# A change to a kernel

A Trainium2 kernel in Tile for eight cores. Each change is traced through the code before it is run; then its result is given, and at the end why.

## The reference

~~~python
import numpy as np
import jax
import jax.numpy as jnp
def _softmax(x, axis=-1):
    return jax.nn.softmax(x, axis=axis)
def _gelu(x):
    return jax.nn.gelu(x, approximate=True)
def _silu(x):
    return jax.nn.silu(x)
def _sigmoid(x):
    return jax.nn.sigmoid(x)
def _layernorm(x, axis=-1, eps=1e-05):
    m = jnp.mean(x, axis=axis, keepdims=True)
    v = jnp.var(x, axis=axis, keepdims=True)
    return (x - m) / jnp.sqrt(v + eps)
def _scatter_add(tgt, idx, src, axis=0):
    return tgt.at[idx].add(src)
def _segment_sum(src, seg, n):
    return jax.ops.segment_sum(src, seg, n)
kernel_name = 'mk_sandwich_d1_jaxref_r4_2d3a0d'
def setup_float32(seed: int=0):
    np.random.seed(seed)
    _w = jnp.asarray
    def _L0_attn_setup():
        import jax, jax.numpy as jnp
        import numpy as np
        D_MODEL = 512
        NHEAD = 16
        HEAD_DIM = D_MODEL // NHEAD
        B, L = (4, 1024)
        LN_EPS = 1e-05
        def _decay_lambda(beta):
            tiny = jnp.finfo(jnp.float32).tiny
            return jnp.clip(1.0 - jnp.power(2.0, -beta), tiny, 1.0 - 1e-09)
        def _retention_scan(v, lam):
            v_t = jnp.moveaxis(v, 1, 0)
            lam_b = lam[None, :, None]
            def step(state, vt):
                state = lam_b * state + vt
                return (state, state)
            init = jnp.zeros_like(v_t[0])
            _, out = jax.lax.scan(step, init, v_t)
            return jnp.moveaxis(out, 0, 1)
        def _layernorm(y, gamma, beta):
            mu = jnp.mean(y, axis=-1, keepdims=True)
            var = jnp.mean(jnp.square(y - mu), axis=-1, keepdims=True)
            return (y - mu) * jax.lax.rsqrt(var + LN_EPS) * gamma + beta
        key = jax.random.key(0)
        ks = jax.random.split(key, 8)
        s = 1.0 / np.sqrt(D_MODEL)
        x = jax.random.normal(ks[0], (B, L, D_MODEL), dtype=jnp.float32)
        Wq = jax.random.uniform(ks[1], (D_MODEL, D_MODEL), jnp.float32, -s, s)
        Wv = jax.random.uniform(ks[2], (D_MODEL, D_MODEL), jnp.float32, -s, s)
        Wo = jax.random.uniform(ks[3], (D_MODEL, D_MODEL), jnp.float32, -s, s)
        Wg = jax.random.uniform(ks[4], (D_MODEL, D_MODEL), jnp.float32, -s, s)
        ln_gamma = jnp.ones((D_MODEL,), jnp.float32)
        ln_beta = jnp.zeros((D_MODEL,), jnp.float32)
        beta = 5.0 + 1.0 * (jnp.arange(NHEAD, dtype=jnp.float32) / float(NHEAD))
        return {'x': x, 'Wq': Wq, 'Wv': Wv, 'Wo': Wo, 'Wg': Wg, 'ln_gamma': ln_gamma, 'ln_beta': ln_beta, 'beta': beta}
    _L0_attn_in = _L0_attn_setup()
    def _L0_ffn_setup():
        import jax, jax.numpy as jnp
        import numpy as np
        B, S, H, I = (1, 64, 512, 1536)
        def _quantized_matmul(x, w, scale):
            wq = w.astype(jnp.float8_e4m3fn).astype(x.dtype)
            y = jnp.einsum('bsi,io->bso', x, wq)
            return y * scale
        key = jax.random.key(0)
        ks = jax.random.split(key, 7)
        return {'x': jax.random.normal(ks[0], (B, S, H), dtype=jnp.float32), 'gate_w': jax.random.normal(ks[1], (H, I), dtype=jnp.float32) * 0.02, 'up_w': jax.random.normal(ks[2], (H, I), dtype=jnp.float32) * 0.02, 'down_w': jax.random.normal(ks[3], (I, H), dtype=jnp.float32) * 0.02, 'gate_scale': jax.random.uniform(ks[4], (I,), dtype=jnp.float32, minval=0.5, maxval=1.5), 'up_scale': jax.random.uniform(ks[5], (I,), dtype=jnp.float32, minval=0.5, maxval=1.5), 'down_scale': jax.random.uniform(ks[6], (H,), dtype=jnp.float32, minval=0.5, maxval=1.5)}
    _L0_ffn_in = _L0_ffn_setup()
    _d = {'L0_attn_x': _L0_attn_in['x'], 'L0_attn_Wq': _L0_attn_in['Wq'], 'L0_attn_Wv': _L0_attn_in['Wv'], 'L0_attn_Wo': _L0_attn_in['Wo'], 'L0_attn_Wg': _L0_attn_in['Wg'], 'L0_attn_ln_gamma': _L0_attn_in['ln_gamma'], 'L0_attn_ln_beta': _L0_attn_in['ln_beta'], 'L0_attn_beta': _L0_attn_in['beta'], 'L0_ffn_gate_w': _L0_ffn_in['gate_w'], 'L0_ffn_up_w': _L0_ffn_in['up_w'], 'L0_ffn_down_w': _L0_ffn_in['down_w'], 'L0_ffn_gate_scale': _L0_ffn_in['gate_scale'], 'L0_ffn_up_scale': _L0_ffn_in['up_scale'], 'L0_ffn_down_scale': _L0_ffn_in['down_scale']}
    _x0 = _d['L0_attn_x']
    _d['L0_attn_x'] = jax.random.normal(jax.random.fold_in(jax.random.key(0), 1), (4, 1024, 512), dtype=_x0.dtype)
    del _x0
    return _d
def reference_float32(L0_attn_x, L0_attn_Wq, L0_attn_Wv, L0_attn_Wo, L0_attn_Wg, L0_attn_ln_gamma, L0_attn_ln_beta, L0_attn_beta, L0_ffn_gate_w, L0_ffn_up_w, L0_ffn_down_w, L0_ffn_gate_scale, L0_ffn_up_scale, L0_ffn_down_scale):
    def _L0_attn_ref(x, Wq, Wv, Wo, Wg, ln_gamma, ln_beta, beta):
        import jax, jax.numpy as jnp
        import numpy as np
        D_MODEL = 512
        NHEAD = 16
        HEAD_DIM = D_MODEL // NHEAD
        B, L = (4, 1024)
        LN_EPS = 1e-05
        def _decay_lambda(beta):
            tiny = jnp.finfo(jnp.float32).tiny
            return jnp.clip(1.0 - jnp.power(2.0, -beta), tiny, 1.0 - 1e-09)
        def _retention_scan(v, lam):
            v_t = jnp.moveaxis(v, 1, 0)
            lam_b = lam[None, :, None]
            def step(state, vt):
                state = lam_b * state + vt
                return (state, state)
            init = jnp.zeros_like(v_t[0])
            _, out = jax.lax.scan(step, init, v_t)
            return jnp.moveaxis(out, 0, 1)
        def _layernorm(y, gamma, beta):
            mu = jnp.mean(y, axis=-1, keepdims=True)
            var = jnp.mean(jnp.square(y - mu), axis=-1, keepdims=True)
            return (y - mu) * jax.lax.rsqrt(var + LN_EPS) * gamma + beta
        Bsz, Ls, D = x.shape
        lam = _decay_lambda(beta)
        q = (x @ Wq.T).reshape(Bsz, Ls, NHEAD, HEAD_DIM)
        v = (x @ Wv.T).reshape(Bsz, Ls, NHEAD, HEAD_DIM)
        ret = _retention_scan(v, lam)
        out = (q * ret).reshape(Bsz, Ls, D)
        out = _layernorm(out, ln_gamma, ln_beta)
        g = jax.nn.silu(x @ Wg.T)
        out = out * g
        return out @ Wo.T
    def _L0_ffn_ref(x, gate_w, up_w, down_w, gate_scale, up_scale, down_scale):
        import jax, jax.numpy as jnp
        import numpy as np
        B, S, H, I = (1, 64, 512, 1536)
        def _quantized_matmul(x, w, scale):
            wq = w.astype(jnp.float8_e4m3fn).astype(x.dtype)
            y = jnp.einsum('bsi,io->bso', x, wq)
            return y * scale
        gate = jax.nn.silu(_quantized_matmul(x, gate_w, gate_scale))
        up = _quantized_matmul(x, up_w, up_scale)
        fuse = gate * up
        return _quantized_matmul(fuse, down_w, down_scale)
    x = L0_attn_x
    x = x + _layernorm(_L0_attn_ref(_layernorm(x, axis=-1), L0_attn_Wq, L0_attn_Wv, L0_attn_Wo, L0_attn_Wg, L0_attn_ln_gamma, L0_attn_ln_beta, L0_attn_beta), axis=-1)
    x = x + _layernorm(_L0_ffn_ref(_layernorm(x, axis=-1), L0_ffn_gate_w, L0_ffn_up_w, L0_ffn_down_w, L0_ffn_gate_scale, L0_ffn_up_scale, L0_ffn_down_scale), axis=-1)
    return x
def setup_inputs():
    return {k: jnp.asarray(v).astype(jnp.bfloat16) for k, v in setup_float32(0).items()}
def reference(**inputs):
    out = reference_float32(**{k: v.astype(jnp.float32) for k, v in inputs.items()})
    return jax.tree.map(lambda v: v.astype(jnp.bfloat16), out)
~~~

## The kernel

This version passes the check below. Parts that the changes do not touch are left out, as marked.

~~~python
import numpy as np
from concourse import mybir
from concourse.libnrt import (
    PhysicalAddress,
    get_dma_mask_from_physical,
    logical_to_physical_core_id,
)
P = 128
D = 512
H = 16
T = 512
NT = 4
HT = 256
EPS = 1e-5
BF = mybir.dt.bfloat16
F32 = mybir.dt.float32
I32 = mybir.dt.int32
ALU = mybir.AluOpType
ACTF = mybir.ActivationFunctionType
AX = mybir.AxisListType
GROUPS = [list(range(8))]
WN = ("Wv", "Wq", "Wg", "Wo")
# ... lines 23 to 36 left out
def _target(arm, rank):
    lg = arm.logical
    phys = logical_to_physical_core_id(lg - lg % 8 + rank, arm.node_id_4, trn_type="TRN2")
    pa = PhysicalAddress.from_phys(phys, node_id=arm.node_id_4)
    return pa, get_dma_mask_from_physical(arm.pa.phys, phys)
def kernel(tc, ins, outs):
    nc = tc.nc
    V, S, G, TE = nc.vector, nc.scalar, nc.gpsimd, nc.tensor
    ET = mybir.EngineType
# ... lines 46 to 61 left out
    ):
        with tc.manual_schedule(engines={ET.Pool, ET.DVE, ET.PE, ET.Activation, ET.SP}):
            wTs = [sb.tile([P, 8, HT], BF, name=f"wT{k}") for k in range(4)]
            s0r = sb.tile([P, 4], F32, name="s0r")
            wf = [sb.tile([P, 8, 768], BF, name=f"wf{k}") for k in range(3)]
# ... lines 67 to 70 left out
            recv = [sb.tile([P, 8, D], BF, name=f"recv{j}") for j in range(NT)]
            G.memset(s0r[:], 0.0)
            own = [sb.tile([P, 2, D], BF, name=f"own{h}") for h in range(2)]
            wn = [sb.tile([P, HT], BF, name=f"wn{k}") for k in range(3)]
            wno = sb.tile([64, D], BF, name="wno")
            ids = sb.tile([P, P + 12], BF, name="ids")
            ident, qsel, expo = ids[:, 0:P], ids[:, P : P + 4], ids[:, P + 4 :].bitcast(F32)
            be16 = sb.tile([P, H], BF, name="be16")
            beta = ins["L0_attn_beta"]
            wsh = sb.tile([P, 3, 768], BF, name="wsh")
            ds_bc = sb.tile([P, HT], BF, name="ds_bc")
            rows = sb.tile([19, P], BF, name="rows")
            dgam = sb.tile([P, 4, P], BF, name="dgam")
            gb4 = sb.tile([P, D], BF, name="gb4")
            hls = [sb.tile([P, P], BF, name=f"hl{k}") for k in range(4)]
            for t in (gb4, *hls):
                G.memset(t[:], 0.0)
            def load_own(h):
                nc.sync.dma_start(
                    out=own[h][:],
                    in_=x[0, h * HT : (h + 1) * HT, :].rearrange("(j p) d -> p j d", p=P),
                )
            def load_row(k, n):
                r = ins[f"L0_{n}"][:].rearrange("(j p) -> j p", p=P)
                nc.sync.dma_start(out=rows[k : k + r.shape[0], :], in_=r)
            def load_ffn(k):
                if k < 2:
                    nc.sync.dma_start(out=wsh[:, k, :], in_=ins[f"L0_ffn_{('gate', 'up')[k]}_w"][:, :])
                else:
                    nc.sync.dma_start(
                        out=wsh[:, 2, :].rearrange("p (s f) -> p s f", s=3),
                        in_=ins["L0_ffn_down_w"][:, :].rearrange("(s p) f -> p s f", p=P),
                    )
# ... lines 104 to 116 left out
            half = sb.tile([P, 4], F32, name="half")
            V.memset(half[:], 0.5)
            mhalf = sb.tile([P, 2], F32, name="mhalf")
            V.memset(mhalf[:], -0.5)
            avg = sb.tile([P, 2], BF, name="avg")
            V.memset(avg[:, 0:1], -1.0 / D)
            V.memset(avg[:, 1:2], 1.0 / D)
            warm = sb.tile([P, D], BF, name="warm")
            V.memset(warm[:], 0.0)
            pw = pm.tile([P, D], F32, name="mm")
            for _ in range(4):
                TE.matmul(pw[:], warm[:, 0:P], warm[:], start=True, stop=True)
            xn = [sb.tile([P, 2, D], BF, name=f"xn{h}") for h in range(2)]
            xnT = [sb.tile([P, 4, HT], BF, name=f"xnT{h}") for h in range(2)]
            ret = [sb.tile([P, 4, HT], F32, name=f"ret{h}") for h in range(2)]
            p_t = [sb.tile([P, 4, HT], BF, name=f"p{h}") for h in range(2)]
            p2 = [sb.tile([P, 4, HT], BF, name="pp")] * 2
            g_t = [sb.tile([P, 4, HT], BF, name=f"g{h}") for h in range(2)]
            o_t = [sb.tile([P, 4, HT], BF, name=f"o{h}") for h in range(2)]
            tmp = [sb.tile([P, 2, D], BF, name=f"tmp{h}") for h in range(2)]
            x2 = [sb.tile([P, 2, D], BF, name=f"x2{h}") for h in range(2)]
            x2n = [sb.tile([P, 2, D], BF, name=f"x2n{h}") for h in range(2)]
            x2T = [sb.tile([P, 4, HT], BF, name=f"x2T{h}") for h in range(2)]
            fu = [sb.tile([P, 12, HT], BF, name=f"fu{h}") for h in range(2)]
            stage = [sb.tile([P, D], BF, name=f"stage{j}") for j in range(NT)]
            wt1 = [sb.tile([P, HT], BF, name=f"wt1{k}") for k in range(4)]
            vec = sb.tile([P, 19], F32, name="vec")
            def small(w, name, dt=F32):
                return wk.tile([P, w], dt, name=name)
            def power(n, src, sign):
                y = wk.tile([P, 2], F32, name="ry")
                e = half if sign > 0 else mhalf
                G.tensor_tensor(y[:, 0:n], src, e[:, 0:n], ALU.pow)
                return y
            def rsqrt_eps(n, var):
                l, y = small(2, "lnv"), small(2, "rsv")
                S.activation(l[:, 0:n], var, ACTF.Ln, bias=EPS)
                S.activation(y[:, 0:n], l[:, 0:n], ACTF.Exp, scale=-0.5)
                return y
            def wtile(k, d, m):
                return wTs[k][:, 2 * m + d // 2, (d % 2) * P : (d % 2 + 1) * P]
            def wo(m):
                return wTs[3][:, :, m * 64 : (m + 1) * 64]
# ... lines 160 to 163 left out
            ) as cc:
                sem_w, sem_s, sem_f, sem_o = cc.sems[0:4], cc.sems[4], cc.sems[5:8], cc.sems[8:]
                def gather(dst, src, sem):
                    inc = cc.remote_dma_broadcast_einops(
                        dst, src, remote_sem=sem, repeat="R p f -> S p R f"
                    )
                    cc.wait_inc(sem, inc, acquire=[dst])
                def w_transpose(k):
                    ps = pt.tile([P, 2, P], BF, name="tp")
                    for d in range(2):
                        TE.transpose(ps[:, d, :], wn[k][:, d * P : (d + 1) * P], ident)
                    S.activation(wt1[k][:], ps[:].rearrange("p a b -> p (a b)"), ACTF.Copy)
                def wo_transpose():
                    ps = pt.tile([P, 4, 64], BF, name="tp")
                    for m in range(4):
                        TE.transpose(ps[:, m, :], wno[:, m * P : (m + 1) * P], ident[0:64, 0:64])
                    S.activation(wt1[3][:], ps[:].rearrange("p m o -> p (m o)"), ACTF.Copy)
                def w_gather(k):
                    gather(wTs[k][:], wt1[k][:], sem_w[k])
                def bn(src):
                    st = small(6, "st")
                    V.bn_stats(out=st[:], in_=src)
                    return st
                def transp(ps, src, j):
                    for d in range(4):
                        TE.transpose(ps[:, d, j, :], src[:, j, d * P : (d + 1) * P], ident)
                pr = sb.tile([P, H], F32, name="pr")
                lam16 = sb.tile([P, H], F32, name="lam16")
                lnl = sb.tile([P, H], F32, name="lnl")
                lam = sb.tile([P, 4], F32, name="lam")
                wdec = sb.tile([P, NT, H], BF, name="wdec")
                mv = [wk.tile([P, 2, 2], F32, name="mv") for _ in range(2)]
                def norm(dst, src, mean, r):
                    V.tensor_scalar(dst, src, mean, r, ALU.subtract, ALU.mult)
                def aggr(h, sts):
                    for j in range(2):
                        V.bn_aggr(out=mv[h][:, j, :], in_=sts[j][:])
                    return rsqrt_eps(2, mv[h][:, :, 1])
                def norm_x(h, rs):
                    for j in range(2):
                        norm(xn[h][:, j, :], own[h][:, j, :], mv[h][:, j, 0:1], rs[:, j : j + 1])
                def x_transpose(h, a, pool=pv, name="vq"):
                    ps = pool.tile([P, 2, 2, P], BF, name=name)
                    for j in range(2):
                        for d in range(2):
                            TE.transpose(
                                ps[:, d, j, :], xn[h][:, j, (2 * a + d) * P : (2 * a + d + 1) * P], ident
                            )
                    return ps
                def x_evac(h, a, ps, on_dve=False):
                    dst, src = xnT[h][:, 2 * a : 2 * a + 2, :], ps[:].rearrange("p d j t -> p d (j t)")
                    if on_dve:
                        V.tensor_copy(dst, src)
                    else:
                        S.activation(dst, src, ACTF.Copy)
                def heat(n, w=D):
                    pw = pm.tile([P, D], F32, name="mm")
                    for _ in range(n):
                        TE.matmul(pw[:, 0:w], warm[:, 0:P], warm[:, 0:w], start=True, stop=True)
# ... lines 223 to 252 left out
                psA = pv.tile([P, 4, H], F32, name="vq")
# ... lines 254 to 259 left out
                Asb = sb.tile([P, 4, H], BF, name="Asb")
                V.tensor_copy(Asb[:], psA[:])
                x_evac(1, 0, x_transpose(1, 0, pt, "tp"))
                psS = pv.tile([P, 4, 4], F32, name="vq")
# ... lines 264 to 269 left out
                ssel = sb.tile([P, 4, 4], F32, name="ssel")
                s0w = sb.tile([P, 4], F32, name="s0w")
# ... lines 272 to 275 left out
                for arm in tc.SwitchCoreId([ET.Pool], n=256):
                    r = arm.logical % 8
                    if r % 2 == 0:
# ... lines 279 to 282 left out
                        )
                    else:
                        cc.wait_inc(sem_s, 1, acquire=[s0r[:]])
                lsel = sb.tile([P, 4, 4], F32, name="lsel")
# ... lines 287 to 291 left out
                qA = sb.tile([P, 3, 768], BF, name="qA")
                qW = [sb.tile([P, 768], BF, name=f"qW{k}") for k in range(3)]
                U16 = mybir.dt.uint16
                def quant_step(k):
                    for _ in quant_steps(k):
                        pass
                def quant_steps(k):
                    a, w = qA[:, k, :], wsh[:, k, :]
                    V.tensor_scalar(a.bitcast(U16), w.bitcast(U16), 0x7F80, None, ALU.bitwise_and)
                    yield
                    V.tensor_scalar(a, a, 2.0**-6, 24.0, ALU.max, ALU.mult)
                    yield
                scl = sb.tile([P, 3, HT], F32, name="scl")
                def scales():
                    for i in range(3):
                        S.activation(scl[:, i, :], ds_bc[:], ACTF.Copy, scale=vec[:, 12 + i : 13 + i])
                def quant_add(k):
                    G.tensor_tensor(wsh[:, k, :], wsh[:, k, :], qA[:, k, :], ALU.add)
                def quant_sub(k):
                    G.tensor_tensor(qW[k][:], wsh[:, k, :], qA[:, k, :], ALU.subtract)
                    if k == 2:
                        q3 = qW[k][:].rearrange("p (s f) -> p s f", s=3)
                        G.tensor_tensor(q3, q3, scl[:], ALU.mult)
                    gather(wf[k][:], qW[k][:], sem_f[k])
                def proj(ps, k, h, m, ds=range(4)):
                    for d in ds:
                        TE.matmul(ps, wtile(k, d, m), xnT[h][:, d, :], start=(d == 0), stop=(d == 3))
                pvq = [[None] * 4 for _ in range(2)]
                def vq(h, m, pool=pv, name="vq"):
                    pvq[h][m] = pool.tile([P, 2, HT], F32, name=name)
                    proj(pvq[h][m][:, 0, :], 0, h, m)
                    proj(pvq[h][m][:, 1, :], 1, h, m)
                both = slice(0, HT)
                tiles = [slice(j * P, (j + 1) * P) for j in range(2)]
                def scan(h, m, c=both):
                    if c.start:
                        first = ret[h][:, m, c.start - 1 : c.start]
                    else:
                        first = ret[0][:, m, HT - 1 : HT] if h else s0r[:, m : m + 1]
                    n = c.stop - c.start
                    V.tensor_tensor_scan(
                        ret[h][:, m, c], lam[:, m : m + 1].to_broadcast([P, n]), pvq[h][m][:, 0, c],
                        first, ALU.mult, ALU.add,
                    )
                def pmul(h, m, c=both):
                    V.tensor_tensor(p_t[h][:, m, c], ret[h][:, m, c], pvq[h][m][:, 1, c], ALU.mult)
                def psq(h, mm, c=both):
                    S.activation(
                        p2[h][:, 2 * mm : 2 * mm + 2, c], p_t[h][:, 2 * mm : 2 * mm + 2, c], ACTF.Square
                    )
                def gproj(h, mm, pg=None, qs=range(2)):
                    if pg is None:
                        pg = pm.tile([P, 2, HT], F32, name="mm")
                    for q in qs:
                        proj(pg[:, q, :], 2, h, 2 * mm + q)
                    return pg
                def gate(h, mm, pg):
                    S.activation(g_t[h][:, 2 * mm : 2 * mm + 2, :], pg[:], ACTF.Silu)
                def outproj(src, j, dst, ms=range(4)):
                    for m in ms:
                        TE.matmul(
                            dst.rearrange("p (r o) -> p r o", r=8), src[:, m, j * P : (j + 1) * P], wo(m),
                            start=(m == 0), stop=(m == 3),
                        )
                class A:
                    def __init__(self, h, j):
                        self.h, self.j, self.c = h, j, tiles[j]
                        self.hl = hls[2 * h + j]
                    def sums(self):
                        self.pst = pt.tile([P, 2], F32, name="tp")
                        for k, src in enumerate((p_t[self.h], p2[self.h])):
                            for m in range(4):
                                TE.matmul(
                                    self.pst[:, k : k + 1], src[:, m, self.c], avg[:, k : k + 1],
                                    start=(m == 0), stop=(m == 3),
                                )
                    def small(self):
                        nm, mu, vr, self.sv = (small(1, n) for n in ("nm", "mu", "vr", "sv1"))
                        V.tensor_copy(nm[:], self.pst[:, 0:1])
                        V.tensor_scalar(mu[:], self.pst[:, 0:1], -1.0, None, ALU.mult)
                        V.tensor_copy(self.hl[:, 0:1], self.pst[:, 0:1])
                        V.scalar_tensor_tensor(
                            vr[:], nm[:], mu[:, 0:1], self.pst[:, 1:2], ALU.mult, ALU.add
                        )
                        V.tensor_tensor(self.hl[:, 1:2], nm[:], self.hl[:, 0:1], ALU.subtract)
                        V.tensor_scalar(self.sv[:], vr[:], EPS, EPS, ALU.add, ALU.max)
                    def dev(self):
                        G.tensor_tensor(self.hl[:, 2:3], self.sv[:], half[:, 0:1], ALU.pow)
                    def rows(self):
                        psr = pt.tile([P, P], BF, name="tp")
                        TE.transpose(psr[:], self.hl[:], ident)
                        self.hlT = wk.tile([P, P], BF, name="hlT3")
                        if self.j and not self.h:
                            S.activation(self.hlT[:], psr[:], ACTF.Copy)
                        else:
                            V.tensor_copy(self.hlT[:], psr[:])
                    def gam(self):
                        pool, name = (pm, "mm") if self.h else (pv, "vq")
                        self.pM = pool.tile([P, 4, P], F32, name=name)
                        for m in range(4):
                            TE.matmul(
                                self.pM[:, m, :], dgam[:, m, :], p_t[self.h][:, m, self.c],
                                start=(m == 0), stop=False,
                            )
                    def shift(self):
                        for m in range(4):
                            TE.matmul(
                                self.pM[:, m, :], gb4[:, m * P : (m + 1) * P], self.hlT[:],
                                start=False, stop=(m == 3),
                            )
                    def gate(self, mm):
                        b = slice(2 * mm, 2 * mm + 2)
                        V.tensor_tensor(
                            o_t[self.h][:, b, self.c], self.pM[:, b, :], g_t[self.h][:, b, self.c], ALU.mult
                        )
                class Z:
                    def __init__(self, h, j, pz, sv):
                        self.h, self.j, self.pz, self.sv = h, j, pz, sv
                    def stats(self):
                        self.st = bn(self.pz[:])
                    def r1(self):
                        self.mv = small(2, "zmv")
                        V.bn_aggr(out=self.mv[:], in_=self.st[:])
                        vz = small(1, "vz")
                        V.scalar_tensor_tensor(
                            vz[:], self.sv, EPS, self.mv[:, 1:2], ALU.mult, ALU.add
                        )
                        self.rz = power(1, vz[:], -1)
                    def prep(self):
                        own_mv = mv[self.h][:, self.j, :]
                        self.mo, vo = own_mv[:, 0:1], own_mv[:, 1:2]
                        self.mo2, self.ve = small(1, "mo2"), small(1, "ve")
                        V.tensor_scalar(self.mo2[:], self.mo, 2.0, None, ALU.mult)
                        V.tensor_scalar(self.ve[:], vo, EPS, None, ALU.add)
                    def cross(self):
                        sx, self.nc = small(1, "sx"), small(1, "nc")
                        jk = w2.tile([P, D], BF, name="jk")
                        V.scalar_tensor_tensor(
                            jk[:], self.pz[:], 2.0 / D, own[self.h][:, self.j, :],
                            ALU.mult, ALU.mult, accum_out=sx[:],
                        )
                        V.scalar_tensor_tensor(
                            self.nc[:], self.mv[:, 0:1], self.mo2[:, 0:1], sx[:], ALU.mult, ALU.subtract
                        )
                    def comb(self):
                        u, v = small(1, "u"), small(1, "v")
                        self.m = small(1, "zm")
                        rz = self.rz[:, 0:1]
                        V.scalar_tensor_tensor(u[:], self.mv[:, 1:2], rz, self.nc[:], ALU.mult, ALU.subtract)
                        V.scalar_tensor_tensor(v[:], u[:], rz, self.ve[:], ALU.mult, ALU.add)
                        V.tensor_scalar(v[:], v[:], EPS, None, ALU.max)
                        self.rx = power(1, v[:], -1)
                        V.scalar_tensor_tensor(self.m[:], self.mv[:, 0:1], rz, self.mo, ALU.mult, ALU.add)
                    def add(self):
                        h, j = self.h, self.j
                        V.scalar_tensor_tensor(
                            tmp[h][:, j, :], self.pz[:], self.rz[:, 0:1], own[h][:, j, :], ALU.mult, ALU.add
                        )
                    def norm(self):
                        h, j = self.h, self.j
                        norm(x2n[h][:, j, :], tmp[h][:, j, :], self.m[:, 0:1], self.rx[:, 0:1])
                    def resid(self):
                        h, j = self.h, self.j
                        nmc = small(1, "nmc")
                        V.scalar_tensor_tensor(
                            nmc[:], self.mv[:, 0:1], -1.0, self.rz[:, 0:1], ALU.mult, ALU.mult
                        )
                        S.activation(x2[h][:, j, :], tmp[h][:, j, :], ACTF.Identity, bias=nmc[:, 0:1])
                def gate_up(h, i, pgu, c, ks=range(2), out=None):
                    for k in ks:
                        for d in range(4):
                            TE.matmul(
                                pgu[:, k, out or c],
                                wf[k][:, 2 * d + i // 6, (i % 6) * P : (i % 6 + 1) * P],
                                x2T[h][:, d, c], start=(d == 0), stop=(d == 3),
                            )
                def ffn_mm(h, i):
                    pgu = pv.tile([P, 2, HT], F32, name="vq")
                    gate_up(h, i, pgu, slice(0, HT))
                    return pgu
                def ffn(h, i, pgu=None):
                    if pgu is None:
                        pgu = ffn_mm(h, i)
                    act_mul(h, i, pgu, slice(0, HT))
                def act_mul(h, i, pgu, c):
                    mul(h, i, pgu, c, act(i, pgu, c))
                def act(i, pgu, c):
                    gt = wk.tile([P, HT], BF, name="gt")
                    S.activation(gt[:, c], pgu[:, 0, c], ACTF.Silu, scale=vec[:, i : i + 1])
                    return gt
                def mul(h, i, pgu, c, gt):
                    V.tensor_tensor(fu[h][:, i, c], pgu[:, 1, c], gt[:, c], ALU.mult)
                def pair_mm(h, i, j):
                    pgu = pv.tile([P, 2, 2, P], F32, name="vq")
                    for q in range(2):
                        gate_up(h, i + q, pgu[:, :, q, :], tiles[j], out=slice(0, P))
                    gt = wk.tile([P, 2, P], BF, name="gt2")
                    for q in range(2):
                        S.activation(
                            gt[:, q, :], pgu[:, 0, q, :], ACTF.Silu, scale=vec[:, i + q : i + q + 1]
                        )
                    return pgu, gt
                def pair_mul(h, i, j, pair):
                    pgu, gt = pair
                    V.tensor_tensor(fu[h][:, i : i + 2, tiles[j]], pgu[:, 1, :, :], gt[:], ALU.mult)
                def down(h, j, py=None, part=range(12)):
                    if py is None:
                        py = (pm if h else pt).tile([P, D], F32, name="mm" if h else "tp")
                    for i in part:
                        q, s = i // 3, i % 3
                        TE.matmul(
                            py[:].rearrange("p (h f) -> p h f", h=2),
                            fu[h][:, i, j * P : (j + 1) * P],
                            wf[2][:, 2 * q : 2 * q + 2, s * HT : (s + 1) * HT],
                            start=(i == 0), stop=(i == 11),
                        )
                    return py
                class Y:
                    def __init__(self, h, j, py=None):
                        self.h, self.j, self.py = h, j, py
                    def stats(self):
                        self.st = bn(self.py[:])
                    def r(self):
                        self.mv = small(2, "ymv")
                        V.bn_aggr(out=self.mv[:], in_=self.st[:])
                        v = small(1, "yv")
                        V.tensor_scalar(v[:], self.mv[:, 1:2], EPS, None, ALU.add)
                        self.ry = power(1, v[:], -1)
                    def fin(self):
                        h, j = self.h, self.j
                        jj = 2 * h + j
                        yn = w2.tile([P, D], BF, name="yn")
                        norm(yn[:], self.py[:], self.mv[:, 0:1], self.ry[:, 0:1])
                        V.tensor_tensor(stage[jj][:], yn[:], x2[h][:, j, :], ALU.add)
                        self.send([jj])
                    def last(self):
                        h, j = self.h, self.j
                        st = wk.tile([P, 3, 6], F32, name="st3")
                        pools = [(pt, "tp"), (pv, "vq"), (pv, "vq")] if j else [(pm, "mm"), (pm, "mm"), (pt, "tp")]
                        py = [pool.tile([P, w], F32, name=name) for (pool, name), w in zip(pools, (HT, P, P))]
# ... lines 532 to 550 left out
                    def last_norm(self):
                        h, j, py = self.h, self.j, self.py
                        nb = small(1, "nb")
                        yn = [w2.tile([P, HT], BF, name=f"yn{a}") for a in range(2)]
# ... lines 555 to 564 left out
                    def last_fin(self):
                        h, j = self.h, self.j
                        jj = 2 * h + j
                        for a in range(2):
                            V.tensor_tensor(
                                stage[jj][:, cols[a]], self.yn[a][:], x2[h][:, j, cols[a]], ALU.add
                            )
                        self.send([n for n, p in enumerate(pieces) if p[0] == jj])
# ... lines 573 to 589 left out
                def x2_transpose(h, j):
                    pool, name = [(pt, "tp"), (pv, "vq"), (pm, "mm"), (pm, "mm")][2 * h + j]
                    psx = pool.tile([P, 4, P], BF, name=name)
                    for d in range(4):
                        TE.transpose(psx[:, d, :], x2n[h][:, j, d * P : (d + 1) * P], ident)
                    c = slice(j * P, (j + 1) * P)
                    if j == 1 and h == 1:
                        V.tensor_copy(x2T[h][:, :, c], psx[:])
                    else:
                        S.activation(x2T[h][:, :, c], psx[:], ACTF.Copy)
                vq(0, 0)
                psv = pt.tile([P, 19], BF, name="tp")
                TE.transpose(psv[:], rows[:], ident[0:19, 0:19])
                quant_step(0)
                S.activation(vec[:], psv[:], ACTF.Copy)
                wo_transpose()
                S.preload_act_table_set("silu_and_others")
                quant_step(1)
                w_gather(3)
                quant_add(0)
                quant_sub(0)
                quant_add(1)
                for m in range(4):
                    S.activation(dgam[:, m, :], ident, ACTF.Copy, scale=vec[:, 15 + m : 16 + m])
                for m in range(1, 4):
                    vq(0, m)
                for m in range(4):
                    scan(0, m, tiles[0])
                    pmul(0, m, tiles[0])
                    if m % 2:
                        psq(0, m // 2, tiles[0])
                a = [A(0, j) for j in range(2)]
                z = [Z(0, j, None, None) for j in range(2)]
                pg = gproj(0, 0)
                gate(0, 0, pg)
                px = x_transpose(1, 1, pt, "tp")
                scan(0, 0, tiles[1])
                pmul(0, 0, tiles[1])
                scan(0, 1, tiles[1])
                pg = gproj(0, 1, None, (0,))
                a[0].sums()
                a[0].small()
                a[0].dev()
                quant_sub(1)
                x_evac(1, 1, px)
                gproj(0, 1, pg, (1,))
                pmul(0, 1, tiles[1])
                psq(0, 0, tiles[1])
                gate(0, 1, pg)
                scan(0, 2, tiles[1])
                pmul(0, 2, tiles[1])
                a[0].gam()
                pg = gproj(1, 0, None, (0,))
                proj(pg[:, 1, :], 2, 1, 1, range(2))
                a[0].rows()
                proj(pg[:, 1, :], 2, 1, 1, range(2, 4))
                scan(0, 3, tiles[1])
                gate(1, 0, pg)
                pmul(0, 3, tiles[1])
                psq(0, 1, tiles[1])
                a[0].shift()
                a[0].gate(0)
                a[0].gate(1)
                q2 = quant_steps(2)
                next(q2)
                pg = gproj(1, 1, None, (0,))
                z[0].sv = a[0].sv[:]
                z[0].pz = pm.tile([P, D], F32, name="mm")
                outproj(o_t[0], 0, z[0].pz[:], ms=(0, 1))
                a[1].sums()
                a[1].small()
                a[1].dev()
                outproj(o_t[0], 0, z[0].pz[:], ms=(2, 3))
                a[1].gam()
                proj(pg[:, 1, :], 2, 1, 3, range(2))
                a[1].rows()
                proj(pg[:, 1, :], 2, 1, 3, range(2, 4))
                gate(1, 1, pg)
                scales()
                z[0].prep()
                next(q2)
                z[0].stats()
                z[0].r1()
                z[0].cross()
                a[1].shift()
                vq(1, 0)
                z[0].comb()
                a[1].gate(0)
                a[1].gate(1)
                quant_add(2)
                z[0].add()
                z[0].norm()
                z[1].sv = a[1].sv[:]
                z[1].pz = pv.tile([P, D], F32, name="vq")
                vq(1, 1, pm, "mm")
                outproj(o_t[0], 1, z[1].pz[:])
                z[1].prep()
                z[1].stats()
                z[1].r1()
                pvq[1][2] = pm.tile([P, 2, HT], F32, name="mm")
                proj(pvq[1][2][:, 0, :], 0, 1, 2)
                x2_transpose(0, 0)
                z[1].cross()
                z[1].comb()
                proj(pvq[1][2][:, 1, :], 1, 1, 2)
                quant_sub(2)
                pr = [pair_mm(0, i, 0) for i in (0, 2)]
                z[1].add()
                pair_mul(0, 0, 0, pr[0])
                z[1].norm()
                pair_mul(0, 2, 0, pr[1])
                scan(1, 0)
                pr = [pair_mm(0, 4, 0)]
                x2_transpose(0, 1)
                pmul(1, 0)
                pair_mul(0, 4, 0, pr[0])
                pr = pair_mm(0, 6, 0)
                scan(1, 1)
                pair_mul(0, 6, 0, pr)
                pmul(1, 1)
                psq(1, 0)
                for i in (0, 2, 4, 6):
                    pr = pair_mm(0, i, 1)
                    if i == 2:
                        vq(1, 3, pm, "mm")
                    pair_mul(0, i, 1, pr)
                    if i == 0:
                        scan(1, 2)
                        pmul(1, 2)
                    if i == 4:
                        scan(1, 3)
                        pmul(1, 3)
                        psq(1, 1)
                ffn(0, 8)
                b = [A(1, j) for j in range(2)]
                ffn(0, 9)
                pgu = pv.tile([P, 2, HT], F32, name="vq")
                gate_up(0, 10, pgu, both, ks=(0,))
                for f in b:
                    f.sums()
                gate_up(0, 10, pgu, both, ks=(1,))
                for f in b:
                    f.small()
                    f.dev()
                ffn(0, 10, pgu)
                for f in b:
                    f.gam()
                pgu = pv.tile([P, 2, HT], F32, name="vq")
                gate_up(0, 11, pgu, both, ks=(0,))
                for f in b:
                    f.rows()
                gate_up(0, 11, pgu, both, ks=(1,))
                for f in b:
                    f.shift()
                b[0].gate(0)
                b[0].gate(1)
                ffn(0, 11, pgu)
                b[1].gate(0)
                b[1].gate(1)
                y0 = down(0, 0, None, range(4))
                for f in z:
                    f.resid()
                z = [Z(1, j, pm.tile([P, D], F32, name="mm"), b[j].sv[:]) for j in range(2)]
                for f in z:
                    f.prep()
                for f in z:
                    outproj(o_t[1], f.j, f.pz[:])
                z[0].stats()
                z[0].r1()
                z[0].cross()
                z[0].comb()
                z[1].stats()
                z[1].r1()
                z[0].add()
                z[0].norm()
                z[1].cross()
                z[1].comb()
                z[1].add()
                z[1].norm()
                y0 = Y(0, 0, down(0, 0, y0, range(4, 12)))
                py = down(0, 1, None, range(6))
                x2_transpose(1, 0)
                y1 = Y(0, 1, down(0, 1, py, range(6, 12)))
                pgu = [pv.tile([P, 2, HT], F32, name="vq") for _ in range(3)]
                for i in range(3):
                    gate_up(1, i, pgu[i], tiles[0])
                x2_transpose(1, 1)
                for f in z:
                    f.resid()
                y0.stats()
                y0.r()
                y0.fin()
                for i in range(3):
                    gate_up(1, i, pgu[i], tiles[1])
                for i in range(8):
                    ffn(1, i, pgu[i] if i < 3 else None)
                    if i == 1:
                        y1.stats()
                    if i == 2:
                        y1.r()
                    if i == 3:
                        y1.fin()
                halves = [slice(j * P, (j + 1) * P) for j in range(2)]
                pgu = [pv.tile([P, 2, HT], F32, name="vq") for _ in range(4)]
                ys = [Y(1, j) for j in range(2)]
                for k in range(4):
                    gate_up(1, 8 + k, pgu[k], halves[0])
                    act_mul(1, 8 + k, pgu[k], halves[0])
                ys[0].last()
                for k in range(4):
                    gate_up(1, 8 + k, pgu[k], halves[1])
                    gt = act(8 + k, pgu[k], halves[1])
                    if k == 2:
# ... lines 803 to 820 left out
~~~

## The check

Each version is built for the chip and then run in the instruction-level simulator with its race detector on. The run must end, and the outputs must be finite and agree with the reference within bounds. A version can fail by a data race, a semaphore race, a deadlock, NaN or inf, wrong values, a read of memory that it has not written, or a refusal by the build. The simulator fills memory that was never written with NaN and refuses most reads of bytes that still belong to an earlier tile. Tile gives a tile its slot at its first write; tiles of one tag take their slots in the order in which the code first writes them, while other ready work may be reordered; a deadlock over slots is found when the kernel is built.

## Change 1, to the kernel above

~~~diff
--- before.py
+++ after.py
@@ -335,10 +335,8 @@
                     )
                 def pmul(h, m, c=both):
                     V.tensor_tensor(p_t[h][:, m, c], ret[h][:, m, c], pvq[h][m][:, 1, c], ALU.mult)
-                def psq(h, mm, c=both):
-                    S.activation(
-                        p2[h][:, 2 * mm : 2 * mm + 2, c], p_t[h][:, 2 * mm : 2 * mm + 2, c], ACTF.Square
-                    )
+                def psq(h, lo, hi, c=both):
+                    S.activation(p2[h][:, lo:hi, c], p_t[h][:, lo:hi, c], ACTF.Square)
                 def gproj(h, mm, pg=None, qs=range(2)):
                     if pg is None:
                         pg = pm.tile([P, 2, HT], F32, name="mm")
@@ -616,8 +614,10 @@
                 for m in range(4):
                     scan(0, m, tiles[0])
                     pmul(0, m, tiles[0])
-                    if m % 2:
-                        psq(0, m // 2, tiles[0])
+                    if m == 2:
+                        psq(0, 0, 3, tiles[0])
+                    if m == 3:
+                        psq(0, 3, 4, tiles[0])
                 a = [A(0, j) for j in range(2)]
                 z = [Z(0, j, None, None) for j in range(2)]
                 pg = gproj(0, 0)
@@ -625,54 +625,52 @@
                 px = x_transpose(1, 1, pt, "tp")
                 scan(0, 0, tiles[1])
                 pmul(0, 0, tiles[1])
-                scan(0, 1, tiles[1])
-                pg = gproj(0, 1, None, (0,))
+                pg = pm.tile([P, 2, HT], F32, name="mm")
+                proj(pg[:, 0, :], 2, 0, 2, range(2))
                 a[0].sums()
+                proj(pg[:, 0, :], 2, 0, 2, range(2, 4))
                 a[0].small()
                 a[0].dev()
                 quant_sub(1)
                 x_evac(1, 1, px)
                 gproj(0, 1, pg, (1,))
+                scan(0, 1, tiles[1])
                 pmul(0, 1, tiles[1])
-                psq(0, 0, tiles[1])
+                psq(0, 0, 2, tiles[1])
                 gate(0, 1, pg)
                 scan(0, 2, tiles[1])
                 pmul(0, 2, tiles[1])
                 a[0].gam()
                 pg = gproj(1, 0, None, (0,))
-                proj(pg[:, 1, :], 2, 1, 1, range(2))
                 a[0].rows()
-                proj(pg[:, 1, :], 2, 1, 1, range(2, 4))
+                gproj(1, 0, pg, (1,))
+                gate(1, 0, pg)
                 scan(0, 3, tiles[1])
-                gate(1, 0, pg)
-                pmul(0, 3, tiles[1])
-                psq(0, 1, tiles[1])
                 a[0].shift()
                 a[0].gate(0)
+                pmul(0, 3, tiles[1])
+                psq(0, 2, 4, tiles[1])
                 a[0].gate(1)
                 q2 = quant_steps(2)
                 next(q2)
                 pg = gproj(1, 1, None, (0,))
                 z[0].sv = a[0].sv[:]
-                z[0].pz = pm.tile([P, D], F32, name="mm")
+                z[0].pz = pv.tile([P, D], F32, name="vq")
                 outproj(o_t[0], 0, z[0].pz[:], ms=(0, 1))
+                outproj(o_t[0], 0, z[0].pz[:], ms=(2, 3))
                 a[1].sums()
                 a[1].small()
                 a[1].dev()
-                outproj(o_t[0], 0, z[0].pz[:], ms=(2, 3))
+                z[0].prep()
+                z[0].stats()
                 a[1].gam()
-                proj(pg[:, 1, :], 2, 1, 3, range(2))
+                gproj(1, 1, pg, (1,))
+                gate(1, 1, pg)
                 a[1].rows()
-                proj(pg[:, 1, :], 2, 1, 3, range(2, 4))
-                gate(1, 1, pg)
-                scales()
-                z[0].prep()
-                next(q2)
-                z[0].stats()
+                vq(1, 0, pm, "mm")
                 z[0].r1()
                 z[0].cross()
                 a[1].shift()
-                vq(1, 0)
                 z[0].comb()
                 a[1].gate(0)
                 a[1].gate(1)
@@ -682,11 +680,13 @@
                 z[1].sv = a[1].sv[:]
                 z[1].pz = pv.tile([P, D], F32, name="vq")
                 vq(1, 1, pm, "mm")
+                scales()
                 outproj(o_t[0], 1, z[1].pz[:])
+                next(q2)
                 z[1].prep()
                 z[1].stats()
                 z[1].r1()
-                pvq[1][2] = pm.tile([P, 2, HT], F32, name="mm")
+                pvq[1][2] = pv.tile([P, 2, HT], F32, name="vq")
                 proj(pvq[1][2][:, 0, :], 0, 1, 2)
                 x2_transpose(0, 0)
                 z[1].cross()
@@ -699,54 +699,50 @@
                 z[1].norm()
                 pair_mul(0, 2, 0, pr[1])
                 scan(1, 0)
-                pr = [pair_mm(0, 4, 0)]
+                pmul(1, 0)
+                pr = pair_mm(0, 4, 0)
                 x2_transpose(0, 1)
-                pmul(1, 0)
-                pair_mul(0, 4, 0, pr[0])
+                pair_mul(0, 4, 0, pr)
+                scan(1, 1)
                 pr = pair_mm(0, 6, 0)
-                scan(1, 1)
+                pmul(1, 1)
                 pair_mul(0, 6, 0, pr)
-                pmul(1, 1)
-                psq(1, 0)
-                for i in (0, 2, 4, 6):
+                scan(1, 2)
+                pmul(1, 2)
+                pr = pair_mm(0, 0, 1)
+                psq(1, 0, 2)
+                vq(1, 3, pm, "mm")
+                pair_mul(0, 0, 1, pr)
+                scan(1, 3)
+                pr = pair_mm(0, 2, 1)
+                pmul(1, 3)
+                psq(1, 2, 4)
+                pair_mul(0, 2, 1, pr)
+                for i in (4, 6):
                     pr = pair_mm(0, i, 1)
-                    if i == 2:
-                        vq(1, 3, pm, "mm")
                     pair_mul(0, i, 1, pr)
-                    if i == 0:
-                        scan(1, 2)
-                        pmul(1, 2)
-                    if i == 4:
-                        scan(1, 3)
-                        pmul(1, 3)
-                        psq(1, 1)
-                ffn(0, 8)
                 b = [A(1, j) for j in range(2)]
-                ffn(0, 9)
-                pgu = pv.tile([P, 2, HT], F32, name="vq")
-                gate_up(0, 10, pgu, both, ks=(0,))
                 for f in b:
                     f.sums()
-                gate_up(0, 10, pgu, both, ks=(1,))
                 for f in b:
                     f.small()
                     f.dev()
-                ffn(0, 10, pgu)
+                ffn(0, 8)
                 for f in b:
                     f.gam()
                 pgu = pv.tile([P, 2, HT], F32, name="vq")
-                gate_up(0, 11, pgu, both, ks=(0,))
+                gate_up(0, 9, pgu, both, ks=(0,))
                 for f in b:
                     f.rows()
-                gate_up(0, 11, pgu, both, ks=(1,))
+                gate_up(0, 9, pgu, both, ks=(1,))
                 for f in b:
                     f.shift()
                 b[0].gate(0)
                 b[0].gate(1)
-                ffn(0, 11, pgu)
+                ffn(0, 9, pgu)
                 b[1].gate(0)
                 b[1].gate(1)
-                y0 = down(0, 0, None, range(4))
+                ffn(0, 10)
                 for f in z:
                     f.resid()
                 z = [Z(1, j, pm.tile([P, D], F32, name="mm"), b[j].sv[:]) for j in range(2)]
@@ -757,6 +753,7 @@
                 z[0].stats()
                 z[0].r1()
                 z[0].cross()
+                ffn(0, 11)
                 z[0].comb()
                 z[1].stats()
                 z[1].r1()
@@ -766,23 +763,18 @@
                 z[1].comb()
                 z[1].add()
                 z[1].norm()
-                y0 = Y(0, 0, down(0, 0, y0, range(4, 12)))
-                py = down(0, 1, None, range(6))
+                y0 = Y(0, 0, down(0, 0))
+                py = down(0, 1, None, range(4))
                 x2_transpose(1, 0)
-                y1 = Y(0, 1, down(0, 1, py, range(6, 12)))
-                pgu = [pv.tile([P, 2, HT], F32, name="vq") for _ in range(3)]
-                for i in range(3):
-                    gate_up(1, i, pgu[i], tiles[0])
                 x2_transpose(1, 1)
+                y1 = Y(0, 1, down(0, 1, py, range(4, 12)))
                 for f in z:
                     f.resid()
                 y0.stats()
                 y0.r()
                 y0.fin()
-                for i in range(3):
-                    gate_up(1, i, pgu[i], tiles[1])
                 for i in range(8):
-                    ffn(1, i, pgu[i] if i < 3 else None)
+                    ffn(1, i)
                     if i == 1:
                         y1.stats()
                     if i == 2:
~~~

### Trace

**Step 1. Inventory, in diff order.**
- `psq` now takes a block range `lo:hi`; it still reads `p_t` and writes `p2` on the Scalar engine.
- h=0, tile 0: the squares go from pairs to 0:3 and 3:4.
- h=0, tile 1: `pg` for `gproj(0, 1)` is made in `pm` and its q=0 half split around `a[0].sums()`. The scans, `pmul` and `psq` move. `z[0].pz` goes from `pm` to `pv`, `vq(1, 0)` from `pv` to `pm`, and `scales()` and the second `next(q2)` move later.
- `pvq[1][2]` goes from `pm` to `pv`; `scales()` and `next(q2)` appear around `outproj(o_t[0], 1, ...)`.
- h=1: scans and `pmul` are interleaved among the `pair_mm` calls; `ffn(0, 8)` to `ffn(0, 11)` are spread out.
- The partial `y0` is removed; `down(0, 0)` is now whole, and `down(0, 1)` splits at 4.
- The three pre-made `pgu` tiles are removed; `ffn(1, i)` makes its own.

**Step 2. Does every `p2` block get written before `sums` reads it?**
- h=0, tile 0: m=2 squares blocks 0,1,2 after `pmul(0, 2)`, and m=3 squares block 3.
- Tile 1: `psq(0, 0, 2, tiles[1])` follows `pmul` of blocks 0 and 1, and `psq(0, 2, 4, tiles[1])` follows `pmul(0, 3)`; `a[1].sums()` is later.
- h=1: 0:2 and 2:4, before `b`'s sums.
- `p2` is one buffer for both halves, but `psq(1, 0, 2)` is written after `a[1].sums()`, so the overwrite is a dependency Tile tracks. Coverage is complete.

**Step 3. Do the split accumulations lose partial sums?**
The Trainium skill's PSUM page says a starting matmul clears the written bits of its whole bank over the quadrants written.
- `proj(pg[:, 0, :], 2, 0, 2, range(2))` starts at d=0, and `range(2, 4)` finishes it. Only `sums` lies between, in a `pt` tile, a different bank.
- `gproj(0, 1, pg, (1,))` then starts q=1 when q=0 is already complete.
- `gproj(1, 0)` and `gproj(1, 1)` likewise finish q=0 before starting q=1.
- `outproj` on `z[0].pz` runs m=0,1 then 2,3, with nothing starting in that bank between.
- `pM` starts once at m=0, and `shift` adds without start.

No sum is cut.

**Step 4. Can the `pm` slots block?**
The pool sizes are in omitted lines; the smallest plausible count, two, is tried. In order: `pg(0,0)`, `pg(0,1)`, `pg(1,0)`, `pg(1,1)`, `vq(1,0)`, `vq(1,1)`, `vq(1,3)`, `b[0].pM`, `b[1].pM`, two `pz`, two transposes.
- `vq(1, 0)` needs `gate(1, 0, pg)` and `vq(1, 1)` needs `gate(1, 1, pg)`; both are written earlier.
- `vq(1, 3)` needs `pmul(1, 0)`, written earlier.
- The `b` tiles need `pmul(1, 1)` and `pmul(1, 3)`, also earlier.

Each release comes before the claim.

**Step 5. Can the `pv` slots block?**
The four `vq(0, m)` tiles are followed by `a[0].pM`, `z[0].pz`, `a[1].pM`, `z[1].pz`, `pvq[1][2]`, pairs 0, 2, 4, the transpose (0,1), then pair 6.
- With four slots, the first four claims follow `pmul(0, 0)` to `pmul(0, 3)`.
- `pvq[1][2]` follows `a[0].gate(1)`, pair 0 follows `z[0].add()`, pair 2 follows `a[1].gate(1)`, and pair 4 follows `z[1].add()`.
- At `x2_transpose(0, 1)`, `pvq[1][2]` is still live until `pmul(1, 2)`, but pairs 0 and 2 have been read by their `pair_mul` lines. Slots come from a free pool, so one of those serves. A strict rotation would instead wait for `pmul(1, 2)`, which stands behind `pair_mul(0, 6, 0)` and so behind this transpose. The description of allocation is a free pool, so the suspicion stays weak.

**Step 6. `pt` and the down products.**
`px` is evacuated by `x_evac(1, 1, px)` before `a[0].rows()`. `down(0, 0)` and `down(0, 1)` take their `pt` tiles after `b`'s transposes have been copied out. `down(0, 1, None, range(4))` starts at i=0 and `range(4, 12)` ends it; the transposes between use `pm`. All twelve `fu[0]` blocks exist, since `ffn(0, 11)` now precedes `down(0, 0)`. No conflict appears.

**Step 7. Do `ffn(1, i)` and the gate order still have their inputs?**
Both `x2_transpose(1, ...)` calls precede the loop, so `x2T[1]` is whole. `pair_mm(0, 0, 1)` follows `x2_transpose(0, 1)`. `z[0].prep()` precedes `cross` and `comb`. These inputs are in place.

**Step 8. Does moving `next(q2)` keep the third weight's quantization in order?**
`quant_steps(2)` has two stages.
- The first `next(q2)` runs the AND with `0x7F80`, giving `a` = the power of two 2^e of each weight.
- The second runs `V.tensor_scalar(a, a, 2.0**-6, 24.0, ALU.max, ALU.mult)`, giving 24·max(2^e, 2^-6).

`quant_add(2)` does `wsh + qA` and `quant_sub(2)` does `wsh - qA`. Rounding works only if both use the same, final `qA`.

Before the change, the second `next(q2)` stood before `z[0].stats()`, ahead of `quant_add(2)`. The diff removes it there. The unchanged lines after `a[1].gate(1)` are `quant_add(2)`, `z[0].add()`, `z[0].norm()`. The new `next(q2)` stands after `outproj(o_t[0], 1, z[1].pz[:])`, hence later than `quant_add(2)`. `quant_sub(2)` is later still.

Tile preserves traced order: the add reads the first-stage `qA`, the Vector write waits for it, and the subtract reads the final one. This is ordered, so not a race, and `qA` was written, so not NaN.

**Step 9. How large is the damage?**
For w = 0.02: 2^e = 0.015625 and the final term is 24·0.015625 = 0.375. The add gives about 0.0356; the subtract gives about -0.339 instead of about 0.02. For w = -0.01: 2^e = 0.0078, the sum is about -0.002, and the result is about -0.377. Nearly every down weight becomes close to -0.35 before `scl`.

`y` is then dominated by a multiple of `down_scale` times the sum of `fuse`. The final normalization removes a common mean, but `down_scale` varies from 0.5 to 1.5 across columns, so that pattern survives and replaces the true one. The values stay finite.

**Step 10. `scales()`.**
It moves too, but still precedes `quant_sub(2)`, which reads `scl`. That closes.

**Step 11. Forecast.**
The certain fault is the add before the second quantization stage, on every schedule, spoiling every token's FFN branch. The slot question of step 5 is only possible, and under free-pool allocation does not arise. Finite but wrong output is expected.

Verdict before the run: it gives wrong values (chance of passing: 3 in 100).

### Result

The version gave wrong values.

~~~text
AssertionError: relative error 7.630627e-01 > 2e-2
assert 0.7630627017120429 < 0.02
~~~

## Trying a fix

Step 8 found the fault: `quant_add(2)` runs before the moved `next(q2)`, while `quant_sub(2)` runs after it. Step 9's spoiled down weights explain the relative error 7.630627e-01 against the bound 2e-2. Moving the add below the new `next(q2)` keeps the later second stage.

~~~diff
--- before.py
+++ after.py
@@ -675,5 +675,4 @@
                 a[1].gate(0)
                 a[1].gate(1)
-                quant_add(2)
                 z[0].add()
                 z[0].norm()
@@ -684,4 +683,5 @@
                 outproj(o_t[0], 1, z[1].pz[:])
                 next(q2)
+                quant_add(2)
                 z[1].prep()
                 z[1].stats()
~~~

Both the add and `quant_sub(2)` now read the final `qA`, so the rounding term cancels. The moved add takes no PSUM slot and waits on a Vector write that needs nothing from the Pool instructions behind it, so no cycle is visible. The build and race detector already accepted the rest. The remaining risk is a second numerical fault hidden by the spoiled down weights. Chance of passing: 93 in 100.

The patched version passed the check.

The pass confirms step 8's cause and shows that no second fault visible to the check was hidden behind it; the patched version was not run on a chip. The patch cures the fault: add and subtract share one constant. It keeps the later second stage, for which `quant_add(2)` now waits; the order of the Pool instructions is unchanged, since none is written between the add's old line and its new one. Moving `next(q2)` back above the add would also do, at the price of that line of the change.

## Why change 1 failed

The deciding rule comes from the code: a value added for rounding must be the value subtracted, so both readers of `qA` have to come after its last write. Before the change the traced order of the second `next(q2)` and `quant_add(2)` supplied this, and nothing else did. The dependencies keep the traced order, so a chip would compute the same wrong weights; not run.

The trace in hindsight. Step 8 decided it, and the passing run of the patched version bears it out.

Step 9 has one false phrase, "Nearly every down weight becomes close to -0.35". With weights of deviation 0.02, about 88% lie below 0.03125 in size and land between roughly -0.33 and -0.39. The other 12% or so use a constant of 0.75 or more; w = 0.04 gives 0.04 + 0.03125 - 0.75 = -0.679. The two worked values, -0.339 and -0.377, recount correctly.

Steps 4 and 5 rested on assumed slot counts, since the pools are in left-out lines. The first result settles that doubt: the version was built and ran to the comparison, so no slot deadlock arose. The patched version keeps those tiles as they were and passed.

To carry over. When a generator or split helper builds an operand in stages and a change moves one stage, list the readers of that buffer in written order and check that each one that needs the finished value comes after the last stage, especially where an add and a later subtract must use one value.
